# A change to a kernel

A Trainium2 kernel in Tile for eight cores. Each change is traced through the code before it is run; then its result is given, and at the end why.

## The inputs

From the reference program:

~~~python
kernel_name = 'mk_flamingo_gated_d1_seqx_r4_b92c81'
~~~

The reference program's inputs, by name, type and shape, before any split over the cores:

~~~text
x: bfloat16 [2, 1024, 256]
ctx_1024: bfloat16 [2, 77, 256]
g_xattn: bfloat16 [1]
g_ffn: bfloat16 [1]
L0_xattn_ln_gamma: bfloat16 [256]
L0_xattn_ln_beta: bfloat16 [256]
L0_xattn_w_q: bfloat16 [256, 1024]
L0_xattn_w_kv: bfloat16 [256, 2048]
L0_xattn_w_out: bfloat16 [1024, 256]
L0_xattn_b_out: bfloat16 [256]
L0_xattn_gate: bfloat16 [1]
L0_ffn_clip_x: bfloat16 [1]
L0_ffn_clip_down: bfloat16 [1]
L0_ffn_w_gate: bfloat16 [704, 256]
L0_ffn_w_up: bfloat16 [704, 256]
L0_ffn_w_down: bfloat16 [256, 704]
~~~

## The kernel

This version passes the check below.

~~~python
from concourse import mybir, bass
from concourse.libnrt import (
    PhysicalAddress,
    get_dma_mask_from_physical,
    logical_to_physical_core_id,
)
F32 = mybir.dt.float32
BF = mybir.dt.bfloat16
I16 = mybir.dt.int16
I8 = mybir.dt.int8
ALU = mybir.AluOpType
AF = mybir.ActivationFunctionType
X = mybir.AxisListType.X
EPS = 1e-5
ALL = ("core_a", "core_b", "hbm")
def input_shard_spec():
    return {
        "x": ("core_a", ("core_b", "hbm"), None),
        "ctx_1024": ("core_a", None, None),
        "L0_ffn_w_gate": (ALL, None),
        "L0_ffn_w_up": (ALL, None),
        "L0_ffn_w_down": (ALL, None),
    }
def kernel(tc, ins, outs):
    nc = tc.nc
    out = outs[0]
    V, S, G, T = nc.vector, nc.scalar, nc.gpsimd, nc.tensor
    groups = [list(range(8))]
    with (
        tc.sbuf_pool(name="sb", bufs=1) as sb,
        tc.psum_pool(name="ps", bufs=1) as ps,
        tc.manual_schedule(),
    ):
        def st(shape, dt, name):
            return sb.tile(shape, dt, name=name)
        def pt(bank, name, shape=[128, 512], dt=F32):
            return ps.tile(shape, dt, name=name, offset=bank * 2048)
        xt = [st([128, 256], BF, f"xt{t}") for t in range(2)]
        ctx = st([77, 256], BF, "ctxt")
        wk = [st([128, 2, 512], BF, f"wk{h}") for h in range(2)]
        wq = [st([128, 2, 512], BF, f"wq{h}") for h in range(2)]
        wvt = st([128, 2, 2, 512], BF, "wvt")
        wv = [wvt[:, h] for h in range(2)]
        wo = st([128, 8, 256], BF, "wo")
        bo = st([128, 256], BF, "bo")
        bo1 = st([128, 256], F32, "bo1")
        xb = [st([128, 256], BF, f"xb{t}") for t in range(2)]
        gb = st([128, 2, 2], BF, "gb")
        scl = st([128, 5], BF, "scl")
        gun = st([88, 2, 256], BF, "gun")
        dn = st([32, 704], BF, "dn")
        idf = st([128, 128], F32, "idf")
        idb = st([128, 128], BF, "idb")
        wrm = st([128, 256], BF, "wrm")
        GU = st([128, 4, 704], BF, "GU")
        WD = st([128, 7, 256], BF, "WD")
        gus = st([128, 4, 88], BF, "gus")
        wds = st([128, 7, 32], BF, "wds")
        ev1 = st([128, 16], F32, "ev1")
        ev2 = st([128, 8], F32, "ev2")
        full0 = st([128, 8, 256], BF, "full0")
        full = [full0[:], wvt[:].rearrange("p h c (r d) -> p (h c r) d", d=256)]
        nmx = [st([128, 2, 128], BF, f"nmx{g}") for g in range(2)]
        Va = [st([77, 8, 65], BF, f"Va{n}") for n in range(2)]
        epsb = st([128, 2], F32, "epsb")
        mone = st([128, 5], F32, "mone")
        tiny = st([128, 2], F32, "tiny")
        wps = [pt(1, "wps0", [128, 256])]
        def warm(n):
            for _ in range(n):
                T.matmul(wps[-1][:], lhsT=wrm[:, 0:128], rhs=wrm[:], start=True, stop=True)
        w_q = ins["L0_xattn_w_q"][:, :].rearrange("(c p) n -> p c n", p=128)
        w_kv = ins["L0_xattn_w_kv"][:, :].rearrange("(c p) n -> p c n", p=128)
        x_v = ins["x"][0].rearrange("(p t) d -> t p d", t=2)
        nc.sync.dma_start(out=xt[0][:], in_=x_v[0])
        nc.scalar.dma_start(out=xt[1][:], in_=x_v[1])
        nc.gpsimd.dma_start(out=ctx[:], in_=ins["ctx_1024"][0])
        first = wk[0][:]
        for dst, src in ((first, w_kv[:, :, 0:512]), (wv[0], w_kv[:, :, 1024:1536]), (wq[0][:], w_q[:, :, 0:512]),
                         (wq[1][:], w_q[:, :, 512:1024]), (wk[1][:], w_kv[:, :, 512:1024]), (wv[1], w_kv[:, :, 1536:2048])):
            nc.sync.dma_start(out=dst, in_=src)
            if dst is first:
                for k, nm in enumerate(("ln_gamma", "ln_beta")):
                    nc.sync.dma_start(out=gb[:, k], in_=ins["L0_xattn_" + nm][:].rearrange("(c p) -> p c", p=128))
        for k, nm in enumerate(("g_xattn", "L0_xattn_gate", "g_ffn", "L0_ffn_clip_x", "L0_ffn_clip_down")):
            nc.sync.dma_start(out=scl[:, k:k + 1], in_=ins[nm][:].partition_broadcast(128))
        nc.sync.dma_start(out=bo[:], in_=ins["L0_xattn_b_out"][:].partition_broadcast(128))
        nc.sync.dma_start(out=gun[:, 0], in_=ins["L0_ffn_w_gate"][:, :])
        nc.sync.dma_start(out=gun[:, 1], in_=ins["L0_ffn_w_up"][:, :])
        nc.sync.dma_start(out=wo[:], in_=ins["L0_xattn_w_out"][:, :].rearrange("(c p) n -> p c n", p=128))
        V.memset(wrm[:], 1.0)
        V.memset(tiny[:], 0.0)
        V.memset(epsb[:, 0:1], EPS)
        V.memset(epsb[:, 1:2], EPS * EPS)
        V.memset(mone[:], -1.0)
        G.memset(idb[:], 0.0)
        G.affine_select(out=idb[:], in_=idb[:], compare_op=ALU.not_equal, fill=1.0, base=0,
                        pattern=[[-1, 128]], channel_multiplier=1)
        for n in range(2):
            G.memset(Va[n][:, :, 64:65], 1.0)
        nc.gpsimd.dma_start(out=dn[:], in_=ins["L0_ffn_w_down"][:, :])
        G.tensor_copy(idf[:], idb[:])
        for g in range(2):
            V.memset(nmx[g][:], 0.0)
        V.memset(full0[:], 0.0)
        G.memset(wds[:, 5:7], 0.0)
        S.preload_act_table_set("natural_log_exp_and_others")
        warm(11)
        cp = pt(6, "cp", [128, 2, 80], BF)
        for c in range(2):
            T.transpose(cp[:, c, 0:77], ctx[:, c * 128:(c + 1) * 128], idb[0:77, 0:77])
        warm(2)
        cT = st([128, 2, 77], BF, "cT")
        sta = [st([128, 6], F32, f"sta{t}") for t in range(2)]
        mv = st([128, 2, 2], F32, "mv")
        lv = st([128, 2], F32, "lv")
        rs = st([128, 2], F32, "rs")
        xn = [st([128, 256], BF, f"xn{t}") for t in range(2)]
        for t in range(2):
            V.bn_stats(sta[t][:], xt[t][:])
        for t in range(2):
            V.bn_aggr(mv[:, t], sta[t][:])
        S.activation(lv[:], mv[:, :, 1], AF.Ln, scale=1.0 + EPS, bias=epsb[:, 1:2])
        S.activation(rs[:], lv[:], AF.Exp, scale=-0.5)
        V.tensor_copy(cT[:], cp[:, :, 0:77])
        kT = [st([128, 4, 77], BF, f"kT{g}") for g in range(2)]
        def k_half(g):
            kp = pt(g, f"kp{g}")
            for j in range(4):
                for c in range(2):
                    T.matmul(kp[:, j * 77:(j + 1) * 77], lhsT=wk[g][:, c, j * 128:(j + 1) * 128],
                             rhs=cT[:, c], start=(c == 0), stop=(c == 1))
            return kp
        def k_ev(g, kp):
            S.activation(kT[g][:].rearrange("p j k -> p (j k)"), kp[:, 0:308], AF.Copy, scale=0.125)
        kp0 = k_half(0)
        gbf = st([128, 2, 2], F32, "gbf")
        xp = [pt(2 + c, f"xp{c}", [128, 256], BF) for c in range(2)]
        am_w = st([88, 2], F32, "am_w")
        sw = st([88, 2], F32, "sw")
        iw = st([88, 2], F32, "iw")
        am_d = st([32, 1], F32, "am_d")
        sd = st([32, 1], F32, "sd")
        id_ = st([32, 1], F32, "id_")
        for t in range(2):
            V.tensor_scalar(xn[t][:], xt[t][:], mv[:, t, 0:1], rs[:, t:t + 1], op0=ALU.subtract, op1=ALU.mult)
        V.tensor_copy(gbf[:], gb[:])
        for w in range(2):
            T.matmul(wps[-1][:, 0:128], lhsT=wrm[:, 0:128], rhs=wrm[:, 0:128], start=True, stop=True)
        for t in range(2):
            for c in range(2):
                T.transpose(xp[c][:, t * 128:(t + 1) * 128], xn[t][:, c * 128:(c + 1) * 128], idb[:])
        Vp = [pt(7 - n, f"vp{n}") for n in range(1)]
        def v_mm(n, c, lo, hi, start, stop):
            T.matmul(Vp[n][0:77, lo:hi], lhsT=cT[:, c], rhs=wv[n][:, c, lo:hi], start=start, stop=stop)
        for c in range(2):
            v_mm(0, c, 0, 512, c == 0, c == 1)
        xT = [st([128, 256], BF, f"xT{c}") for c in range(2)]
        V.tensor_scalar(xT[0][:], xp[0][:], gbf[:, 0, 0:1], gbf[:, 1, 0:1], op0=ALU.mult, op1=ALU.add)
        S.activation(xT[1][:], xp[1][:], AF.Identity, scale=gbf[:, 0, 1:2], bias=gbf[:, 1, 1:2])
        k_ev(0, kp0)
        V.tensor_reduce(am_d[:], dn[:], axis=X, op=ALU.max, apply_absolute_value=True)
        qT = [st([128, 2, 256], BF, f"qT{q}") for q in range(4)]
        nmT = [st([128, 256], BF, f"nmT{g}") for g in range(2)]
        q0 = [st([128, 256], BF, f"q0{jj}") for jj in range(2)]
        def qv(u, jj):
            return q0[jj] if u == 0 else qT[u][:, jj]
        eT = [st([77, 2, 2, 256], BF, f"eT{u}") for u in range(4)]
        def q_mm(dst, q, jjs):
            for c in range(2):
                for n, jj in enumerate(jjs):
                    j = (q % 2) * 2 + jj
                    T.matmul(dst[:, n * 256:(n + 1) * 256], lhsT=wq[q // 2][:, c, j * 128:(j + 1) * 128], rhs=xT[c][:],
                             start=(c == 0 and n == 0), stop=(c == 1 and n == len(jjs) - 1))
        def q_unit(q, bank):
            qp = pt(bank, f"qp{q}")
            q_mm(qp, q, (0, 1))
            S.copy(qT[q][:].rearrange("p j k -> p (j k)"), qp[:])
        def s_mm(u, bank):
            sp = pt(bank, f"sp{u}", [128, 2, 512])
            for t in range(2):
                for jj in range(2):
                    for par in range(2):
                        lo, hi = par * 64, par * 64 + 64
                        o = (t * 2 + jj) * 77
                        T.matmul(sp[:, par, o:o + 77], lhsT=qv(u, jj)[lo:hi, t * 128:(t + 1) * 128],
                                 rhs=kT[u // 2][lo:hi, (u % 2) * 2 + jj], start=True, stop=True)
            return sp
        def s_max(u, sp):
            o = 2 * (u % 2)
            V.tensor_reduce(nmx[u // 2][:].rearrange("p t (b q) -> p b t q", b=2)[:, :, :, o:o + 2],
                            sp[:, :, 0:308].rearrange("p b (t j k) -> p b t j k", t=2, k=77), axis=X, op=ALU.max, negate=True)
        def nm_mm(n, bank):
            np_ = pt(bank, f"np{n}", [128, 256], BF)
            for t in range(2):
                T.transpose(np_[:, t * 128:(t + 1) * 128], nmx[n][:, t], idb[:])
            return np_
        def e_scores(u, bank):
            sp = pt(bank, f"ep{u}", [128, 2, 512])
            for jj in range(2):
                for par in range(2):
                    lo, hi = par * 64, par * 64 + 64
                    T.matmul(sp[0:77, par, jj * 256:(jj + 1) * 256], lhsT=kT[u // 2][lo:hi, (u % 2) * 2 + jj],
                             rhs=qv(u, jj)[lo:hi, :], start=(jj == 0), stop=False)
            return sp
        def e_exp(u, sp):
            for jj in range(2):
                for par in range(2):
                    lo, hi = par * 64, par * 64 + 64
                    r = lo + 2 * (u % 2) + jj
                    T.matmul(sp[0:77, par, jj * 256:(jj + 1) * 256], lhsT=idb[lo:hi, r:r + 1].to_broadcast([64, 77]),
                             rhs=nmT[u // 2][lo:hi, :], start=False, stop=(jj == 1))
        def e_act(u, sp):
            S.activation(eT[u][:].rearrange("p b j s -> p b (j s)"), sp[0:77], AF.Exp)
        ge = st([128, 5], F32, "ge")
        gr = st([128, 5], F32, "gr")
        th = st([128, 3], F32, "th")
        sg = st([128, 2], F32, "sg")
        c1 = st([128, 1], F32, "c1")
        for jj in range(2):
            qp = pt(4 + jj, f"qp0{jj}", [128, 256])
            q_mm(qp, 0, (jj,))
            (V.tensor_copy if jj else S.copy)(q0[jj][:], qp[:])
        guq = [st([88, 256], I8, f"guq{k}") for k in range(2)]
        gud = [st([88, 256], BF, f"gud{k}") for k in range(2)]
        ids = st([128, 128], F32, "ids")
        idg = st([128, 128], F32, "idg")
        idr = [st([128, 128], F32, f"idr{t}") for t in range(2)]
        dnq = st([32, 704], I8, "dnq")
        dnd = st([32, 704], BF, "dnd")
        q_unit(1, 6)
        q_unit(2, 0)
        V.tensor_copy(Va[0][:, :, 0:64], Vp[0][0:77, :].rearrange("p (h d) -> p h d", d=64))
        G.tensor_scalar(sd[:], am_d[:], 1.0 / 127.0, None, op0=ALU.mult)
        G.tensor_tensor(id_[:], sd[:], mone[0:32, 0:1], op=ALU.pow)
        G.tensor_scalar(dnq[:], dn[:], id_[:, 0:1], None, op0=ALU.mult)
        osb = [st([128, 2, 4, 64], BF, f"osb{u}") for u in range(4)]
        oT = [st([128, 2, 2, 128], BF, f"oT{u}") for u in range(3)]
        oT3 = [st([128, 2, 128], BF, f"oT3{t}") for t in range(2)]
        def av(u, bank):
            op = pt(bank, f"av{u}", [128, 2, 512])
            for t in range(2):
                for h in range(4):
                    T.matmul(op[:, t, h * 65:(h + 1) * 65], lhsT=eT[u][:, h % 2, h // 2, t * 128:(t + 1) * 128],
                             rhs=Va[u // 2][:, (u % 2) * 4 + h], start=True, stop=True)
            return op[:, :, 0:260].rearrange("p t (h e) -> p t h e", e=65)
        rec = [st([128, 2, 4], F32, f"rec{u}") for u in range(4)]
        def av_rec(u, ov):
            V.reciprocal(rec[u][:], ov[:, :, :, 64])
        def av_ev(u, ov):
            V.tensor_tensor(osb[u][:], ov[:, :, :, 0:64],
                            rec[u][:].unsqueeze(3).to_broadcast([128, 2, 4, 64]), op=ALU.mult)
        def o_t(u, bank):
            tp = pt(bank, f"tp{u}", [128, 2, 2, 128], BF)
            for t in range(2):
                for jj in range(2):
                    T.transpose(tp[:, t, jj], osb[u][:, t, 2 * jj:2 * jj + 2].rearrange("p h d -> p (h d)"), idb[:])
            return tp
        def o_ev(u, tp):
            if u == 0:
                V.tensor_scalar(oT[u][:], tp[:], c1[:, 0:1], None, op0=ALU.mult)
            elif u == 1:
                S.activation(oT[u][:], tp[:], AF.Copy, scale=c1[:, 0:1])
            elif u == 2:
                S.copy(oT[u][:], tp[:])
            else:
                for t in range(2):
                    S.copy(oT3[t][:], tp[:, t])
        def proj(u, t):
            for jj in range(2):
                T.matmul(yp[t][:, 0:256], lhsT=oT3[t][:, jj] if u == 3 else oT[u][:, t, jj], rhs=wo[:, 2 * u + jj],
                         start=False, stop=(u == 3 and jj == 1))
        def gu_t():
            gp = pt(1, "gp", [128, 4, 88], BF)
            for k in range(2):
                for c in range(2):
                    T.transpose(gp[:, 2 * k + c], gud[k][:, c * 128:(c + 1) * 128], idb[0:88, 0:88])
            S.copy(gus[:], gp[:])
        sp0 = s_mm(0, 2)
        s_max(0, sp0)
        k_ev(1, k_half(1))
        sp1 = s_mm(1, 4)
        s_max(1, sp1)
        q_unit(3, 6)
        sp2 = s_mm(2, 2)
        s_max(2, sp2)
        ep0 = e_scores(0, 0)
        np0 = nm_mm(0, 7)
        S.activation(ge[:, 0:3], scl[:, 0:3], AF.Exp, scale=2.0)
        S.activation(ge[:, 3:5], scl[:, 3:5], AF.Exp, scale=-1.0)
        S.copy(nmT[0][:], np0[:])
        G.tensor_scalar(ge[:], ge[:], 1.0, None, op0=ALU.add)
        G.tensor_tensor(gr[:, 0:3], ge[:, 0:3], mone[:, 0:3], op=ALU.pow)
        G.tensor_scalar(th[:], gr[:, 0:3], -2.0, 1.0, op0=ALU.mult, op1=ALU.add)
        G.tensor_tensor(c1[:], th[:, 0:1], th[:, 1:2], op=ALU.mult)
        G.tensor_scalar(bo1[:], bo[:], c1[:, 0:1], None, op0=ALU.mult)
        for t in range(2):
            G.tensor_tensor(xb[t][:], xt[t][:], bo1[:], op=ALU.add)
        sp3 = s_mm(3, 4)
        s_max(3, sp3)
        Vp.append(pt(6, "vp1"))
        v_mm(1, 0, 0, 512, True, False)
        e_exp(0, ep0)
        e_act(0, ep0)
        ep1 = e_scores(1, 2)
        e_exp(1, ep1)
        e_act(1, ep1)
        np2 = nm_mm(1, 7)
        V.tensor_copy(nmT[1][:], np2[:])
        v_mm(1, 1, 0, 512, False, True)
        S.activation(Va[1][:, :, 0:64], Vp[1][0:77, :].rearrange("p (h d) -> p h d", d=64), AF.Copy, scale=c1[0:77, 0:1])
        ep2 = e_scores(2, 4)
        e_exp(2, ep2)
        e_act(2, ep2)
        ov0 = av(0, 0)
        ov1 = av(1, 2)
        V.tensor_reduce(am_w[:], gun[:], axis=X, op=ALU.max, apply_absolute_value=True)
        av_rec(0, ov0)
        V.tensor_scalar(sw[:], am_w[:], 1.0 / 127.0, None, op0=ALU.mult)
        av_ev(0, ov0)
        av_rec(1, ov1)
        V.reciprocal(iw[:], sw[:])
        for k in range(2):
            G.tensor_scalar(guq[k][:], gun[:, k], iw[:, k:k + 1], None, op0=ALU.mult)
            G.tensor_scalar(gud[k][:], guq[k][:], sw[:, k:k + 1], None, op0=ALU.mult)
        ep3 = e_scores(3, 6)
        e_exp(3, ep3)
        e_act(3, ep3)
        av_ev(1, ov1)
        o_ev(0, o_t(0, 0))
        ov2 = av(2, 4)
        av_rec(2, ov2)
        av_ev(2, ov2)
        yp = [pt(2 + t, f"yp{t}") for t in range(2)]
        for t in range(2):
            T.matmul(yp[t][:, 0:256], lhsT=idb[:], rhs=xb[t][:], start=True, stop=False)
        o_ev(1, o_t(1, 1))
        ov3 = av(3, 6)
        av_rec(3, ov3)
        av_ev(3, ov3)
        for t in range(2):
            proj(0, t)
        o_ev(2, o_t(2, 4))
        wps.append(pt(5, "wps1", [128, 256]))
        for t in range(2):
            proj(1, t)
        o_ev(3, o_t(3, 0))
        V.reciprocal(gr[:, 3:5], ge[:, 3:5])
        V.tensor_scalar(sg[:], gr[:, 3:5], 1.0 / 127.0, None, op0=ALU.mult)
        V.tensor_scalar(idg[:], idf[:], sg[:, 0:1], None, op0=ALU.mult)
        V.tensor_scalar(ids[:], idf[:], sg[:, 1:2], None, op0=ALU.mult)
        V.tensor_scalar(dnd[:], dnq[:], sd[:, 0:1], None, op0=ALU.mult)
        for u in (2, 3):
            for t in range(2):
                proj(u, t)
        gu_t()
        warm(11)
        coll = tc.collective(replica_groups=groups, shared_outs=[GU[:], WD[:], ev1[:], ev2[:], full[0], full[1]], sems=6)
        cc = coll.__enter__()
        i0 = cc.remote_dma_broadcast_einops(GU[:], gus[:], remote_sem=cc.sems[0], repeat="R p a j -> S p a (R j)")
        stb = [st([128, 6], F32, f"stb{t}") for t in range(2)]
        mv2 = st([128, 2, 2], F32, "mvb")
        ve2 = st([128, 2], F32, "veb")
        rs2 = st([128, 2], F32, "rsb")
        nrs = st([128, 1], F32, "nrs")
        xc = [st([128, 256], F32, f"xc{t}") for t in range(2)]
        xn2 = [st([128, 256], F32, f"xnb{t}") for t in range(2)]
        ax = [st([128, 1], F32, f"ax{t}") for t in range(2)]
        x2 = [st([128, 256], F32, f"x2{t}") for t in range(2)]
        for t in range(2):
            V.bn_stats(stb[t][:], yp[t][:, 0:256])
        for t in range(2):
            V.bn_aggr(mv2[:, t], stb[t][:])
        S.activation(ve2[:], mv2[:, :, 1], AF.Ln, bias=epsb[:, 0:1])
        S.activation(rs2[:], ve2[:], AF.Exp, scale=-0.5)
        S.activation(xc[1][:], yp[1][:, 0:256], AF.Identity, scale=-1.0, bias=mv2[:, 1, 0:1])
        S.activation(idr[1][:], idg[:], AF.Copy, scale=rs2[:, 1:2])
        V.tensor_scalar(xc[0][:], yp[0][:, 0:256], mv2[:, 0, 0:1], None, op0=ALU.subtract)
        S.activation(xn2[0][:], xc[0][:], AF.Copy, scale=rs2[:, 0:1])
        V.tensor_reduce(ax[0][:], xc[0][:], axis=X, op=ALU.max, apply_absolute_value=True)
        V.tensor_scalar(idr[0][:], idg[:], rs2[:, 0:1], None, op0=ALU.mult)
        G.tensor_scalar(nrs[:], rs2[:, 1:2], -1.0, None, op0=ALU.mult)
        S.activation(xn2[1][:], xc[1][:], AF.Copy, scale=nrs[:, 0:1])
        S.activation(tiny[:, 1:2], tiny[:, 0:1], AF.Silu)
        V.tensor_reduce(ax[1][:], xc[1][:], axis=X, op=ALU.max, apply_absolute_value=True)
        x2p = [pt(c, f"x2p{c}") for c in range(2)]
        ap1 = [pt(b, f"ap1{b}", [128, 128], F32) for b in (6, 4)]
        for t in range(2):
            T.matmul(ap1[t][:], lhsT=ax[t][:].to_broadcast([128, 128]), rhs=idr[t][:], start=True, stop=True)
        for t in range(2):
            for c in range(2):
                T.transpose(x2p[c][:, t * 128:(t + 1) * 128], xn2[t][:, c * 128:(c + 1) * 128], idf[:])
        x2T = [st([128, 256], F32, f"x2T{c}") for c in range(2)]
        sm1 = st([128, 2], F32, "sm1")
        for t in range(2):
            V.tensor_reduce(sm1[:, t:t + 1], ap1[t][:], axis=X, op=ALU.max)
        for c in range(2):
            V.tensor_copy(x2T[c][:], x2p[c][:, 0:256])
        i2 = cc.remote_dma_broadcast_einops(ev1[:], sm1[:], remote_sem=cc.sems[2], repeat="R p f -> S p (R f)")
        dp = pt(7, "dp", [128, 6, 32], BF)
        for c in range(5):
            T.transpose(dp[:, c], dnd[:, c * 128:(c + 1) * 128], idb[0:32, 0:32])
        for b in range(2):
            T.transpose(dp[b * 64:(b + 1) * 64, 5], dnd[:, 640:704], idb[0:32, 0:32])
        cc.wait_inc(cc.sems[2], i2, acquire=[ev1[:]])
        sx = st([128, 1], F32, "sx")
        isx = st([128, 1], F32, "isx")
        V.tensor_reduce(sx[:], ev1[:], axis=X, op=ALU.max)
        V.reciprocal(isx[:], sx[:])
        cc.wait_inc(cc.sems[0], i0, acquire=[GU[:]])
        xqi = [st([128, 256], I16, f"xqi{c}") for c in range(2)]
        xq = [st([128, 256], BF, f"xq{c}") for c in range(2)]
        S.activation(xqi[1][:], x2T[1][:], AF.Copy, scale=isx[:, 0:1])
        S.copy(wds[:, 0:5], dp[:, 0:5])
        S.copy(wds[0:64, 5], dp[0:64, 5])
        S.copy(wds[64:128, 6], dp[64:128, 5])
        i1 = cc.remote_dma_broadcast_einops(WD[:], wds[:], remote_sem=cc.sems[1], repeat="R p a j -> S p a (R j)")
        V.tensor_scalar(xqi[0][:], x2T[0][:], isx[:, 0:1], 127.0, op0=ALU.mult, op1=ALU.min)
        V.tensor_scalar(xq[0][:], xqi[0][:], -128.0, None, op0=ALU.max)
        V.tensor_scalar(xq[1][:], xqi[1][:], 127.0, -128.0, op0=ALU.min, op1=ALU.max)
        sl = [st([128, 256], F32, f"sl{k}") for k in range(6)]
        hA = st([128, 4, 256], F32, "hA")
        hB = st([128, 2, 256], F32, "hB")
        amx = st([128, 5], F32, "amx")
        uc = [st([128, 256], F32, f"uc{i}") for i in range(2)]
        am2m = st([128, 1], F32, "am2m")
        ht = {0: hA[:, 0], 2: hA[:, 1], 4: hA[:, 2], 1: hB[:, 0], 3: hB[:, 1], 5: hA[:, 3, 0:128]}
        warm(7)
        def gate_up(dst, w, i):
            for c in range(2):
                if i < 5:
                    T.matmul(dst, lhsT=GU[:, 2 * w + c, i * 128:(i + 1) * 128], rhs=xq[c][:], start=(c == 0), stop=(c == 1))
                else:
                    for t in range(2):
                        T.matmul(dst[t * 64:(t + 1) * 64, :], lhsT=GU[:, 2 * w + c, 640:704],
                                 rhs=xq[c][:, t * 128:(t + 1) * 128], start=(c == 0), stop=(c == 1))
        def h_mul(i, up):
            V.tensor_tensor(ht[i], sl[i][:, 0:256] if i < 5 else sl[i][:, 0:128], up, op=ALU.mult)
        def h_pool(i, up):
            S.copy(uc[i // 2][:], up)
            G.tensor_tensor(ht[i], sl[i][:], uc[i // 2][:], op=ALU.mult)
        def h_max(i):
            V.tensor_reduce(amx[:, i:i + 1], ht[i], axis=X, op=ALU.max, apply_absolute_value=True)
        bank = {0: (0, 1), 1: (7, 6), 2: (0, 4), 3: (7, 5), 4: (0, 1), 5: (6, 4)}
        late = {0: (0,), 1: (), 2: (1, 2), 3: (), 4: (), 5: (3,)}
        for i in range(6):
            n = 256 if i < 5 else 128
            gp_ = pt(bank[i][0], f"hg{i}")
            gate_up(gp_[:, 0:n], 0, i)
            S.activation(sl[i][:, 0:n], gp_[:, 0:n], AF.Silu, scale=sx[:, 0:1])
            up = pt(bank[i][1], f"hu{i}")
            gate_up(up[:, 0:n], 1, i)
            (h_pool if i in (1, 3) else h_mul)(i, up[:, 0:n])
            for j in late[i]:
                h_max(j)
        V.tensor_reduce(amx[:, 4:5], hA[:, 2:4].rearrange("p a b -> p (a b)")[:, 0:384], axis=X, op=ALU.max, apply_absolute_value=True)
        for t in range(2):
            S.copy(x2[t][:], yp[t][:, 0:256])
        wps.append(pt(5, "wps2", [128, 256]))
        V.tensor_reduce(am2m[:], amx[:], axis=X, op=ALU.max)
        ap2 = pt(6, "ap2", [128, 128], F32)
        warm(6)
        T.matmul(ap2[:], lhsT=am2m[:].to_broadcast([128, 128]), rhs=ids[:], start=True, stop=True)
        sm2 = st([128, 1], F32, "sm2")
        V.tensor_reduce(sm2[:], ap2[:], axis=X, op=ALU.max)
        i3 = cc.remote_dma_broadcast_einops(ev2[:], sm2[:], remote_sem=cc.sems[3], repeat="R p f -> S p (R f)")
        cc.wait_inc(cc.sems[3], i3, acquire=[ev2[:]])
        cc.wait_inc(cc.sems[1], i1, acquire=[WD[:]])
        sh = st([128, 1], F32, "sh")
        ish = st([128, 1], F32, "ish")
        c2 = st([128, 1], F32, "c2")
        V.tensor_reduce(sh[:], ev2[:], axis=X, op=ALU.max)
        V.reciprocal(ish[:], sh[:])
        quant = {}
        def q_a(name, src, eng):
            shape = [128] + [n for n in src.shape[1:]]
            hi = st(shape, I16, f"hi{name}")
            quant[name] = [hi, st(shape, BF, f"hq{name}")]
            if eng is S:
                S.activation(hi[:], src, AF.Copy, scale=ish[:, 0:1])
            else:
                eng.tensor_scalar(hi[:], src, ish[:, 0:1], None, op0=ALU.mult)
        def q_b(name):
            hi, hq = quant[name]
            V.tensor_scalar(hq[:], hi[:], 127.0, -128.0, op0=ALU.min, op1=ALU.max)
        q_a("a0", hA[:, 0:2, 0:128], V)
        q_a("b0", hB[:, :, 0:128], S)
        q_a("e", hA[:, 3, 0:128], G)
        q_a("c0", hA[:, 2, 0:128], V)
        q_b("a0")
        q_b("c0")
        q_b("b0")
        q_b("e")
        q_a("a1", hA[:, 0:3, 128:256], S)
        q_a("b1", hB[:, :, 128:256], S)
        q_b("a1")
        G.tensor_scalar(c2[:], sh[:], sx[:, 0:1], th[:, 2:3], op0=ALU.mult, op1=ALU.mult)
        yps = [[pt(b, f"yps{b}") for b in bb] for bb in ((7, 4), (6, 0))]
        warm(10)
        ys = [st([128, 256], BF, f"ys{t}") for t in range(2)]
        def h_q(t, i):
            if i % 2:
                return quant[f"b{t}"][1][:, i // 2]
            if t or i < 4:
                return quant[f"a{t}"][1][:, i // 2]
            return quant["c0"][1][:]
        half = [(slice(0, 160), 160), (slice(160, 256), 96)]
        def down(t, h, ii, start, stop):
            cs, w = half[h]
            for n, i in enumerate(ii):
                if i == 5:
                    l, r = quant["e"][1][:], WD[:, 5 + t, cs]
                else:
                    l, r = h_q(t, i), WD[:, i, cs]
                T.matmul(yps[t][h][:, 0:w], lhsT=l, rhs=r, start=start and n == 0, stop=stop and n == len(ii) - 1)
        def out_(t, h):
            cs, w = half[h]
            V.scalar_tensor_tensor(ys[t][:, cs], yps[t][h][:, 0:w], c2[:, 0:1], x2[t][:, cs], op0=ALU.mult, op1=ALU.add)
        q_b("b1")
        down(0, 0, (0, 2, 4, 1, 3, 5), True, True)
        out_(0, 0)
        down(0, 1, (5, 0, 2, 4, 1, 3), True, True)
        out_(0, 1)
        down(1, 0, (0, 2, 4, 5, 1, 3), True, True)
        out_(1, 0)
        down(1, 1, (5, 0, 2, 4, 1, 3), True, True)
        out_(1, 1)
        for arm in tc.SwitchCoreId([mybir.EngineType.Pool], n=128):
            lg = arm.logical
            rank = lg % 8
            phys = lambda l: logical_to_physical_core_id(l, arm.node_id_4, trn_type="TRN2")
            dst = PhysicalAddress.from_phys(phys(lg - rank))
            mask = lambda r: get_dma_mask_from_physical(phys(lg - rank + r), dst.phys)
            for t in range(2):
                cc.remote_dma(full[t][:, rank], ys[t][:], remote_sem=cc.sems[4 + t], pid=dst.pnc, routing_id=dst.rid,
                              dma_engine_mask=mask(rank))
            if rank == 0:
                n = sum(bin(mask(r)).count("1") for r in range(8))
                for t in range(2):
                    cc.wait_inc(cc.sems[4 + t], n, acquire=[full[t]])
        coll.__exit__(None, None, None)
        ov = out[:, :, :].flatten().rearrange("(r p t d) -> t p r d", r=8, t=2, p=128)
        for t in range(2):
            nc.sync.dma_start(out=ov[t], in_=full[t])
~~~

## The check

Each version is built for the chip and then run in the instruction-level simulator with its race detector on. The run must end, and the outputs must be finite and agree with the reference within bounds. A version can fail by a data race, a semaphore race, a deadlock, NaN or inf, wrong values, a read of memory that it has not written, or a refusal by the build. The simulator fills memory that was never written with NaN and refuses most reads of bytes that still belong to an earlier tile. Tile gives a tile its slot at its first write; tiles of one tag take their slots in the order in which the code first writes them, while other ready work may be reordered; a deadlock over slots is found when the kernel is built.

## Change 1, to the kernel above

~~~diff
--- before.py
+++ after.py
@@ -257,9 +257,7 @@
                     T.transpose(tp[:, t, jj], osb[u][:, t, 2 * jj:2 * jj + 2].rearrange("p h d -> p (h d)"), idb[:])
             return tp
         def o_ev(u, tp):
-            if u == 0:
-                V.tensor_scalar(oT[u][:], tp[:], c1[:, 0:1], None, op0=ALU.mult)
-            elif u == 1:
+            if u < 2:
                 S.activation(oT[u][:], tp[:], AF.Copy, scale=c1[:, 0:1])
             elif u == 2:
                 S.copy(oT[u][:], tp[:])
@@ -308,28 +306,39 @@
         np2 = nm_mm(1, 7)
         V.tensor_copy(nmT[1][:], np2[:])
         v_mm(1, 1, 0, 512, False, True)
-        S.activation(Va[1][:, :, 0:64], Vp[1][0:77, :].rearrange("p (h d) -> p h d", d=64), AF.Copy, scale=c1[0:77, 0:1])
+        V.tensor_scalar(Va[1][:, :, 0:64], Vp[1][0:77, :].rearrange("p (h d) -> p h d", d=64), c1[0:77, 0:1], None, op0=ALU.mult)
         ep2 = e_scores(2, 4)
         e_exp(2, ep2)
         e_act(2, ep2)
         ov0 = av(0, 0)
         ov1 = av(1, 2)
-        V.tensor_reduce(am_w[:], gun[:], axis=X, op=ALU.max, apply_absolute_value=True)
+        def gu_max(k):
+            V.tensor_reduce(am_w[:, k:k + 1], gun[:, k], axis=X, op=ALU.max, apply_absolute_value=True)
+        def gu_sw(k):
+            V.tensor_scalar(sw[:, k:k + 1], am_w[:, k:k + 1], 1.0 / 127.0, None, op0=ALU.mult)
+        def gu_iw(k):
+            V.reciprocal(iw[:, k:k + 1], sw[:, k:k + 1])
+        gu_max(0)
         av_rec(0, ov0)
-        V.tensor_scalar(sw[:], am_w[:], 1.0 / 127.0, None, op0=ALU.mult)
+        gu_sw(0)
         av_ev(0, ov0)
+        gu_iw(0)
         av_rec(1, ov1)
-        V.reciprocal(iw[:], sw[:])
-        for k in range(2):
+        gu_max(1)
+        av_ev(1, ov1)
+        gu_sw(1)
+        def gu_q(k):
             G.tensor_scalar(guq[k][:], gun[:, k], iw[:, k:k + 1], None, op0=ALU.mult)
             G.tensor_scalar(gud[k][:], guq[k][:], sw[:, k:k + 1], None, op0=ALU.mult)
+        gu_q(0)
         ep3 = e_scores(3, 6)
         e_exp(3, ep3)
         e_act(3, ep3)
-        av_ev(1, ov1)
+        ov2 = av(2, 4)
         o_ev(0, o_t(0, 0))
-        ov2 = av(2, 4)
         av_rec(2, ov2)
+        gu_iw(1)
+        gu_q(1)
         av_ev(2, ov2)
         yp = [pt(2 + t, f"yp{t}") for t in range(2)]
         for t in range(2):
~~~

### Trace

1. The hunks in order.
 - `o_ev`: `u == 0` moves from `V.tensor_scalar` to `S.activation(... AF.Copy, scale=c1[:, 0:1])`. It touches `tp0` (bank 0), `oT[0]`, `c1`.
 - `Va[1][:, :, 0:64]` evacuation moves from S to V. It touches `vp1` (bank 6), `Va[1]`, `c1[0:77]`.
 - `am_w`, `sw`, `iw` are produced column by column through `gu_max`, `gu_sw`, `gu_iw`, interleaved with `av_rec`/`av_ev`.
 - `gu_q(0)` and `gu_q(1)` replace the G loop; the second comes after `gu_iw(1)`.
 - `av_ev(1, ov1)` moves ahead of `ep3`.
 - `ov2 = av(2, 4)` (banks 4, 5) moves ahead of `o_t(0, 0)` (bank 0).
 No pool tile, tag, size or semaphore count changes.

2. `o_ev(0)` on S: is the operand legal, and is the same factor applied? `tp0` is [128,2,2,128] BF in PSUM, and `oT[0]` is [128,2,2,128] BF in SBUF. The Trainium skill's ScalarE page allows PSUM reads and a scale that is an immediate or a per-partition pointer; `c1[:, 0:1]` is a [128,1] F32 pointer. The multiplication is by `c1`, as before. `c1` is written by `G.tensor_tensor(c1[:], th[:, 0:1], th[:, 1:2], op=ALU.mult)`, earlier in the text. The read of `oT[0]` is `proj(0, t)`, after `o_ev(0, o_t(0, 0))`. Copy is a filler function in every set, so no wrong table arises.

3. `Va[1]` on V: input `Vp[1][0:77, :]` is viewed as [77,8,64], output is [77,8,64] BF in SBUF, and the scalar is `c1[0:77, 0:1]`. There is one PSUM tensor input and a pointer scalar, and all start at partition 0. The PSUM write restriction does not apply, since the output is in SBUF. The count is 8*64 = 512 on both sides. Column 64 comes from `G.memset(Va[n][:, :, 64:65], 1.0)` and is not overwritten. Units 2 and 3 read `Va[u // 2]` = `Va[1]`, scaled once here; `o_ev(2)` and `o_ev(3)` are plain copies. Units 0 and 1 read `Va[0]`, unscaled, and get `c1` in `o_ev`. No unit is scaled twice or missed.

4. Can V now block at `Va[1]` for ever? V waits for PE `v_mm(1, 1, ...)` and for G's `c1`. PE reaches that matmul after `e_exp(1, ep1)` and `nm_mm(1, 7)`, which need `nmT[0]` (S), `nmx[1]` (V, `s_max(3)` earlier), and banks 2, 3 and 7 freed by earlier V and S reads. G's `c1` needs `ge`, written by S before `nmT[0]`, plus G's own earlier instructions, whose inputs are DMA loads and `am_d` from V much earlier. None of those waits on a V instruction after `Va[1]`. This closes.

5. The columns. For k = 0: `gu_max(0)` reads `gun[:, 0]` [88,256] into `am_w[:, 0:1]` [88,1]; `gu_sw(0)` reads `am_w[:, 0:1]` and writes `sw[:, 0:1]`; `gu_iw(0)` writes `iw[:, 0:1]`. For k = 1 the same chain runs on column 1: `gu_max(1)`, `gu_sw(1)`, then `gu_iw(1)` after `av_rec(2, ov2)`. Each writer is before its reader in the text. The old reduction over X of [88,2,256] gave [88,2], so the values agree.

6. Is any `iw` column read by G before it is written? `gu_q(0)` reads `iw[:, 0:1]` and `sw[:, 0:1]`, both already written. `gu_q(1)` is called after `gu_iw(1)` and reads `iw[:, 1:2]`, `sw[:, 1:2]`. The function body is traced at the call, so its position as a `def` before `gu_iw(1)` does not matter. While G runs `gu_q(0)`, V may run `gu_iw(1)`: bytes 0..3 against 4..7 of each partition's row. They are disjoint, so no race. If the dependency were kept per tile instead, V would wait for G's `gu_q(0)`, whose own needs are all earlier on V; no cycle either way.

7. Same-engine read after write on V: the VectorE page says the DRAIN does not make it safe without a semaphore. Tile derives those dependencies from tile accesses, and here most pairs are also separated (`gu_max(0)`, `av_rec(0)`, `gu_sw(0)`). `gu_sw(0)`, `av_ev(0)`, `gu_iw(0)` are separated too. `av_rec(2)` and `av_ev(2)` keep `gu_iw(1)` between them. No V instruction has two SBUF tensor inputs in different quadrants here: `av_ev` takes PSUM plus SBUF, and the others take one tensor.

8. Banks with the new PE order: `av0` (0,1), `av1` (2,3), `ep3` (6,7), `av2` (4,5), `tp0` (0), identity matmuls into `yp` (2 and 3), `tp1` (1), `av3` (6,7).
 - `ep3` needs bank 6 free of `vp1`, last read by the V `Va[1]` instruction, and bank 7 free of `np2`, last read by `V.tensor_copy(nmT[1][:], np2[:])`. Both precede every V wait on `av`.
 - `av2` needs `ep2` read out by `e_act(2)`, `eT[2]` from the same instruction, and `Va[1]` from V. S runs `e_act(2)` with nothing new ahead of it.
 - `tp0` needs `ov0` fully read: `av_rec(0)` and `av_ev(0)`; `osb[0]` comes from the latter.
 - `yp` needs `ov1` read: `av_ev(1)`.
 - `tp1` needs bank 1, the second half of `ov0`, likewise freed by `av_ev(0)`; S's read of `tp0` stays in bank 0.
 - `av3` needs `ep3` read by `e_act(3)`.

9. Could V, PE and S form a ring around `av_rec(2)`? V waits there on PE `av2`; PE before it waits for V `Va[1]`, S `e_act(2)` and, for `e_exp(3)`, `nmT[1]`. All are earlier on their queues. S after `e_act(3)` waits in `o_ev(0)` for PE `o_t(0, 0)`, which comes after `av2` and needs only `av_ev(0)`. PE's next V need is `osb[1]` for `o_t(1, 1)`, from `av_ev(1)`, before `av_rec(2)`. G's `gu_q(1)` waits on V, and V waits on G nowhere in this stretch. No ring.

10. Later readers: `tp2` at bank 4 and `wps1` at bank 5 follow `av_ev(2)`, the last reader of `ov2`. `tp3` at bank 0 follows the S read of `tp0`. `gu_t` reads `gud[0]` and `gud[1]`, both written by `gu_q`, and puts `gp` in bank 1 after `o_ev(1)` on S. The collective section is untouched, and `gus` still comes from `S.copy(gus[:], gp[:])`.

11. Weighing: the arithmetic is unchanged and only engines and positions move. The riskiest new access is `av(2, 4)` reading `Va[1]`, now written by V, ahead of `o_t(0, 0)`; it closes because the V `tensor_scalar` on `Va[1]` stands before every V instruction that waits for an `av` result. The second is G's column read in `gu_q(1)`, closed by `gu_iw(1)` just before it. The forecast is a pass.

Verdict before the run: it passes the check (chance of passing: 95 in 100).

### Result

The version passed the check.

## Why change 1 passed

A near version read memory that it had not written, or went out of bounds:

~~~text
concourse.bass_interp.WorkerFailure: Worker process crashed during simulation: 1 (exit code 1), 2 (exit code 1), 3 (exit code 1), 4 (exit code 1), 5 (exit code 1), 6 (exit code 1), 7 (exit code 1), 8 (exit code 1)
Worker 1 raised RuntimeError: Attempt to read data for sbuf tensor iw_222 (id: 53) accessed memory that's uninitialized
(The other workers' errors are in this exception's `raised`, and on stderr.)
~~~

From that version to this one:

~~~diff
--- before.py
+++ after.py
@@ -328,7 +328,8 @@
         av_ev(1, ov1)
         gu_sw(1)
-        for k in range(2):
+        def gu_q(k):
             G.tensor_scalar(guq[k][:], gun[:, k], iw[:, k:k + 1], None, op0=ALU.mult)
             G.tensor_scalar(gud[k][:], guq[k][:], sw[:, k:k + 1], None, op0=ALU.mult)
+        gu_q(0)
         ep3 = e_scores(3, 6)
         e_exp(3, ep3)
@@ -338,4 +339,5 @@
         av_rec(2, ov2)
         gu_iw(1)
+        gu_q(1)
         av_ev(2, ov2)
         yp = [pt(2 + t, f"yp{t}") for t in range(2)]
~~~

The place that could most easily have broken is column 1 of `iw`. The change splits one `V.reciprocal(iw[:], sw[:])` into two, and puts `gu_iw(1)` far down, after `av_rec(2, ov2)`. `gu_q(1)` reads `iw[:, 1:2]` on G, so it must be traced after that write. It is: `gu_q(1)` stands directly below `gu_iw(1)`, and only `gu_q(0)` stays above, where `gu_iw(0)` has already written `iw[:, 0:1]`.

The near version kept `for k in range(2):` above `ep3`. Its second trip reads `iw[:, k:k + 1]` with k = 1 before any line has written that column. Dependencies come from the order in which the code emits accesses, so a read traced before its writer has no write to wait for. The simulator reported "sbuf tensor iw_222" as uninitialized. The message names the tensor, not the instruction or the column; column 1 follows from the code, since `gu_iw(0)` precedes the loop.

The other moves hold. `Va[1]` is written by V before `ov2 = av(2, 4)` reads it, and `c1` is applied once per unit: in `o_ev` for units 0 and 1, in `Va[1]` for units 2 and 3.

On a chip. No chip run of this version is shown, and a pass in the simulator leaves that open.

The trace in hindsight. The forecast was right. Step 6 decided it: it asked whether G reads an `iw` column before its write and closed this with `gu_q(1)` after `gu_iw(1)`, the same access that failed in the near version.

Step 7 holds: on V, `av_ev(0)` stands between `gu_sw(0)` and `gu_iw(0)`, and `gu_iw(1)` stands between `av_rec(2)` and `av_ev(2)`.

Step 9 is inexact in "PE's next V need is `osb[1]` for `o_t(1, 1)`": the identity matmuls into `yp` come first on PE and already need `av_ev(1)` to have read `ov1` out of banks 2 and 3, as step 8 says. It is the same V instruction, so the argument stands. Step 4 leaves `mone`, which `V.memset(mone[:], -1.0)` writes much earlier, out of the inputs of G's instructions; this changes nothing either.

Step 11 ranked `av(2, 4)` as riskiest, above `gu_q(1)`; the near run shows the latter was the live one. Step 6 leaves the granularity of Tile's dependency tracking open, but argues both cases. The pass settles the doubts about the ring and the banks in the simulator only.

To carry over. When a whole-tile write is split into columns written at different places, check for each column that its writer is emitted before its reader, especially where a loop over the columns used to follow the single write.
